# Decoder layer: layernorm and cross-attention query steps split into separately scheduled plan items, and double-buffered staging for the FFN weight split

A Trainium2 kernel in raw Bass, reviewed for correctness before it was run.

## The reference

~~~python
import numpy as np
import jax
import jax.numpy as jnp
def _softmax(x, axis=-1):
    return jax.nn.softmax(x, axis=axis)
def _gelu(x):
    return jax.nn.gelu(x, approximate=True)
def _silu(x):
    return jax.nn.silu(x)
def _sigmoid(x):
    return jax.nn.sigmoid(x)
def _layernorm(x, axis=-1, eps=1e-05):
    m = jnp.mean(x, axis=axis, keepdims=True)
    v = jnp.var(x, axis=axis, keepdims=True)
    return (x - m) / jnp.sqrt(v + eps)
def _scatter_add(tgt, idx, src, axis=0):
    return tgt.at[idx].add(src)
def _segment_sum(src, seg, n):
    return jax.ops.segment_sum(src, seg, n)
kernel_name = 'mk_decoder_postln_d1_seqx_r8_d7e14a'
def setup_inputs(seed: int=0):
    np.random.seed(seed)
    _w = jnp.asarray
    def _rec_inputs():
        import jax
        import jax.numpy as jnp
        _rk = jax.random.key(seed)
        x = 7.22e-05 + 1 * jax.random.normal(jax.random.fold_in(_rk, 1), (2, 512, 128), jnp.float32)
        _lenS = 512 - jax.random.randint(jax.random.fold_in(_rk, 7), (2,), 0, max(1, 512 // 4) + 1, jnp.int32)
        _lenS2 = 154 - jax.random.randint(jax.random.fold_in(_rk, 8), (2,), 0, max(1, 154 // 4) + 1, jnp.int32)
        _ctx_1024P = jax.random.normal(jax.random.fold_in(_rk, 11), (2, 16, 128), jnp.float32)
        _ctx_1024c = jax.random.dirichlet(jax.random.fold_in(_rk, 511), 0.3 * jnp.ones((16,), jnp.float32), (2, 154))
        _ctx_1024t = jnp.einsum('bsk,bkd->bsd', _ctx_1024c, _ctx_1024P)
        _ctx_1024t = _ctx_1024t * jax.lax.rsqrt(jnp.mean(jnp.square(_ctx_1024t)) + 1e-12) * 0.953939
        ctx_1024 = -1.39393e-06 + 0.999914 * (_ctx_1024t + 0.3 * jax.random.normal(jax.random.fold_in(_rk, 611), (2, 154, 128), jnp.float32))
        return (x, ctx_1024)
    x, ctx_1024 = _rec_inputs()
    def _L0_attn_setup():
        import jax, jax.numpy as jnp
        import numpy as np
        B, M, D, H = (2, 256, 128, 16)
        def _rope(x):
            b, m, d = x.shape
            i = jnp.arange(d // 2, dtype=jnp.float32)
            theta = 10000.0 ** (-2.0 * (i - 1.0) / d)
            ang = jnp.arange(m, dtype=jnp.float32)[:, None] * theta[None, :]
            c, s = (jnp.cos(ang), jnp.sin(ang))
            xe, xo = (x[..., 0::2], x[..., 1::2])
            ye = xe * c + xo * s
            yo = -xe * s + xo * c
            return jnp.stack([ye, yo], axis=-1).reshape(b, m, d)
        key = jax.random.key(seed)
        ks = jax.random.split(key, 8)
        w = lambda k, shape: jax.random.normal(k, shape, jnp.float32) * 0.02
        return {'x': jax.random.normal(ks[0], (B, M, D), jnp.float32), 'wq': w(ks[1], (D, D)), 'wk': w(ks[2], (D, D)), 'wv': w(ks[3], (D, D)), 'in_proj_w': w(ks[4], (3 * D, D)), 'in_proj_b': w(ks[5], (3 * D,)), 'out_w': w(ks[6], (D, D)), 'out_b': w(ks[7], (D,))}
    _L0_attn_all = _L0_attn_setup()
    _L0_attn_in = {k: v for k, v in _L0_attn_all.items() if k in ('wq', 'wk', 'wv', 'in_proj_w', 'in_proj_b', 'out_w', 'out_b')}
    del _L0_attn_all
    def _L0_xattn_setup():
        import jax, jax.numpy as jnp
        import numpy as np
        DIM = 128
        N_HEADS = 16
        HEAD_DIM = DIM // N_HEADS
        GAMMA = 10.0
        def larope_cos_sin(seq_len, gamma, head_dim):
            inv_freq = 1.0 / 10000.0 ** (jnp.arange(0, head_dim, 2, dtype=jnp.float32) / head_dim)
            t = jnp.arange(seq_len, dtype=jnp.float32)
            freqs = jnp.outer(gamma * (t / seq_len), inv_freq)
            emb = jnp.concatenate([freqs, freqs], axis=-1)
            return (jnp.cos(emb), jnp.sin(emb))
        def apply_rope(x, cos, sin):
            d = x.shape[-1] // 2
            x1, x2 = (x[..., :d], x[..., d:])
            c = cos[None, None, :, :d]
            s = sin[None, None, :, :d]
            return jnp.concatenate([x1 * c - x2 * s, x1 * s + x2 * c], axis=-1)
        key = jax.random.key(seed)
        ks = jax.random.split(key, 11)
        B, Lq, Lk = (4, 256, 128)
        std = 1.0 / np.sqrt(DIM)
        inp = {'query': jax.random.normal(ks[0], (B, Lq, DIM), dtype=jnp.float32), 'key': jax.random.normal(ks[1], (B, Lk, DIM), dtype=jnp.float32), 'value': jax.random.normal(ks[2], (B, Lk, DIM), dtype=jnp.float32), 'Wq': jax.random.normal(ks[3], (DIM, DIM), dtype=jnp.float32) * std, 'bq': jnp.zeros((DIM,), dtype=jnp.float32), 'Wk': jax.random.normal(ks[4], (DIM, DIM), dtype=jnp.float32) * std, 'bk': jnp.zeros((DIM,), dtype=jnp.float32), 'Wv': jax.random.normal(ks[5], (DIM, DIM), dtype=jnp.float32) * std, 'bv': jnp.zeros((DIM,), dtype=jnp.float32), 'Wo': jax.random.normal(ks[6], (DIM, DIM), dtype=jnp.float32) * std, 'bo': jnp.zeros((DIM,), dtype=jnp.float32)}
        return inp
    _L0_xattn_all = _L0_xattn_setup()
    _L0_xattn_in = {k: v for k, v in _L0_xattn_all.items() if k in ('Wq', 'bq', 'Wk', 'bk', 'Wv', 'bv', 'Wo', 'bo')}
    del _L0_xattn_all
    def _L0_ffn_setup():
        import jax, jax.numpy as jnp
        import numpy as np
        TOP_K = 2
        key = jax.random.key(seed)
        k0, k1, k2, k3, k4 = jax.random.split(key, 5)
        B, S, H, I, E = (1, 512, 128, 256, 8)
        hidden_states = jax.random.normal(k0, (B, S, H), dtype=jnp.float32)
        wg = jax.random.normal(k1, (E, H), dtype=jnp.float32) * 0.02
        w1 = jax.random.normal(k2, (E, I, H), dtype=jnp.float32) * 0.02
        w3 = jax.random.normal(k3, (E, I, H), dtype=jnp.float32) * 0.02
        w2 = jax.random.normal(k4, (E, H, I), dtype=jnp.float32) * 0.02
        return {'hidden_states': hidden_states, 'wg': wg, 'w1': w1, 'w3': w3, 'w2': w2}
    _L0_ffn_all = _L0_ffn_setup()
    _L0_ffn_in = {k: v for k, v in _L0_ffn_all.items() if k in ('wg', 'w1', 'w3', 'w2')}
    del _L0_ffn_all
    return {'x': x, 'ctx_1024': ctx_1024, 'L0_attn_wq': _L0_attn_in['wq'], 'L0_attn_wk': _L0_attn_in['wk'], 'L0_attn_wv': _L0_attn_in['wv'], 'L0_attn_in_proj_w': _L0_attn_in['in_proj_w'], 'L0_attn_in_proj_b': _L0_attn_in['in_proj_b'], 'L0_attn_out_w': _L0_attn_in['out_w'], 'L0_attn_out_b': _L0_attn_in['out_b'], 'L0_xattn_Wq': _L0_xattn_in['Wq'], 'L0_xattn_bq': _L0_xattn_in['bq'], 'L0_xattn_Wk': _L0_xattn_in['Wk'], 'L0_xattn_bk': _L0_xattn_in['bk'], 'L0_xattn_Wv': _L0_xattn_in['Wv'], 'L0_xattn_bv': _L0_xattn_in['bv'], 'L0_xattn_Wo': _L0_xattn_in['Wo'], 'L0_xattn_bo': _L0_xattn_in['bo'], 'L0_ffn_wg': _L0_ffn_in['wg'], 'L0_ffn_w1': _L0_ffn_in['w1'], 'L0_ffn_w3': _L0_ffn_in['w3'], 'L0_ffn_w2': _L0_ffn_in['w2']}
def reference(x, ctx_1024, L0_attn_wq, L0_attn_wk, L0_attn_wv, L0_attn_in_proj_w, L0_attn_in_proj_b, L0_attn_out_w, L0_attn_out_b, L0_xattn_Wq, L0_xattn_bq, L0_xattn_Wk, L0_xattn_bk, L0_xattn_Wv, L0_xattn_bv, L0_xattn_Wo, L0_xattn_bo, L0_ffn_wg, L0_ffn_w1, L0_ffn_w3, L0_ffn_w2):
    import jax
    import jax.numpy as jnp
    def _L0_attn_ref(x, wq, wk, wv, in_proj_w, in_proj_b, out_w, out_b):
        import jax, jax.numpy as jnp
        import numpy as np
        B, M, D, H = (2, 256, 128, 16)
        def _rope(x):
            b, m, d = x.shape
            i = jnp.arange(d // 2, dtype=jnp.float32)
            theta = 10000.0 ** (-2.0 * (i - 1.0) / d)
            ang = jnp.arange(m, dtype=jnp.float32)[:, None] * theta[None, :]
            c, s = (jnp.cos(ang), jnp.sin(ang))
            xe, xo = (x[..., 0::2], x[..., 1::2])
            ye = xe * c + xo * s
            yo = -xe * s + xo * c
            return jnp.stack([ye, yo], axis=-1).reshape(b, m, d)
        b, m, d = x.shape
        h = H
        hd = d // h
        q = _rope(x @ wq.T)
        k = _rope(x @ wk.T)
        v = _rope(x @ wv.T)
        wqi, wki, wvi = jnp.split(in_proj_w, 3, axis=0)
        bqi, bki, bvi = jnp.split(in_proj_b, 3, axis=0)
        qh = (q @ wqi.T + bqi).reshape(b, m, h, hd)
        kh = (k @ wki.T + bki).reshape(b, m, h, hd)
        vh = (v @ wvi.T + bvi).reshape(b, m, h, hd)
        scores = jnp.einsum('bqhd,bkhd->bhqk', qh, kh) / jnp.sqrt(jnp.float32(hd))
        causal = jnp.tril(jnp.ones((m, m), dtype=bool))
        scores = jnp.where(causal, scores, jnp.float32(-jnp.inf))
        attn = jax.nn.softmax(scores, axis=-1)
        o = jnp.einsum('bhqk,bkhd->bqhd', attn, vh).reshape(b, m, d)
        return o @ out_w.T + out_b
    def _L0_xattn_ref(query, key, value, Wq, bq, Wk, bk, Wv, bv, Wo, bo):
        import jax, jax.numpy as jnp
        import numpy as np
        DIM = 128
        N_HEADS = 16
        HEAD_DIM = DIM // N_HEADS
        GAMMA = 10.0
        def larope_cos_sin(seq_len, gamma, head_dim):
            inv_freq = 1.0 / 10000.0 ** (jnp.arange(0, head_dim, 2, dtype=jnp.float32) / head_dim)
            t = jnp.arange(seq_len, dtype=jnp.float32)
            freqs = jnp.outer(gamma * (t / seq_len), inv_freq)
            emb = jnp.concatenate([freqs, freqs], axis=-1)
            return (jnp.cos(emb), jnp.sin(emb))
        def apply_rope(x, cos, sin):
            d = x.shape[-1] // 2
            x1, x2 = (x[..., :d], x[..., d:])
            c = cos[None, None, :, :d]
            s = sin[None, None, :, :d]
            return jnp.concatenate([x1 * c - x2 * s, x1 * s + x2 * c], axis=-1)
        B, Lq, _ = query.shape
        Lk = key.shape[1]
        scale = HEAD_DIM ** (-0.5)
        def proj(x, W, b, L):
            y = x @ W.T + b
            return y.reshape(B, L, N_HEADS, HEAD_DIM).transpose(0, 2, 1, 3)
        q = proj(query, Wq, bq, Lq)
        k = proj(key, Wk, bk, Lk)
        v = proj(value, Wv, bv, Lk)
        q_cos, q_sin = larope_cos_sin(Lq, GAMMA, HEAD_DIM)
        k_cos, k_sin = larope_cos_sin(Lk, GAMMA, HEAD_DIM)
        q = apply_rope(q, q_cos, q_sin)
        k = apply_rope(k, k_cos, k_sin)
        scores = jnp.einsum('bhqd,bhkd->bhqk', q, k) * scale
        attn = jax.nn.softmax(scores, axis=-1)
        out = jnp.einsum('bhqk,bhkd->bhqd', attn, v)
        out = out.transpose(0, 2, 1, 3).reshape(B, Lq, DIM)
        return out @ Wo.T + bo
    def _L0_ffn_ref(hidden_states, wg, w1, w3, w2):
        import jax, jax.numpy as jnp
        import numpy as np
        TOP_K = 2
        orig_shape = hidden_states.shape
        H = orig_shape[-1]
        E = wg.shape[0]
        x = hidden_states.reshape(-1, H)
        router_logits = x @ wg.T
        probs = jax.nn.softmax(router_logits, axis=-1)
        topk_w, topk_idx = jax.lax.top_k(probs, TOP_K)
        topk_w = topk_w / jnp.sum(topk_w, axis=-1, keepdims=True)
        expert_w = jnp.sum(jax.nn.one_hot(topk_idx, E, dtype=x.dtype) * topk_w[..., None], axis=1)
        h1 = jnp.einsum('th,eih->tei', x, w1)
        h3 = jnp.einsum('th,eih->tei', x, w3)
        y = jnp.einsum('tei,ehi->teh', jax.nn.silu(h1) * h3, w2)
        out = jnp.einsum('te,teh->th', expert_w, y)
        return out.reshape(orig_shape)
    x = _layernorm(x + _L0_attn_ref(x, L0_attn_wq, L0_attn_wk, L0_attn_wv, L0_attn_in_proj_w, L0_attn_in_proj_b, L0_attn_out_w, L0_attn_out_b), axis=-1)
    x = _layernorm(x + _L0_xattn_ref(x, ctx_1024, ctx_1024, L0_xattn_Wq, L0_xattn_bq, L0_xattn_Wk, L0_xattn_bk, L0_xattn_Wv, L0_xattn_bv, L0_xattn_Wo, L0_xattn_bo), axis=-1)
    x = _layernorm(x + _L0_ffn_ref(x, L0_ffn_wg, L0_ffn_w1, L0_ffn_w3, L0_ffn_w2), axis=-1)
    return x
_drawn_inputs = setup_inputs
def setup_inputs(seed=0):
    import zlib
    import numpy as np
    out = dict(_drawn_inputs(seed))
    spreads = {'L0_xattn_bq': (0.0, 0.378),
     'L0_xattn_bk': (0.0, 0.8),
     'L0_xattn_bv': (0.0, 0.1),
     'L0_xattn_bo': (0.0, 0.1)}
    factors = {'L0_attn_wq': 8.0,
     'L0_attn_wk': 8.0,
     'L0_attn_wv': 8.0,
     'L0_attn_in_proj_w': 8.0,
     'L0_attn_in_proj_b': 8.0,
     'L0_attn_out_w': 8.0,
     'L0_attn_out_b': 2.995,
     'L0_ffn_wg': 8.0,
     'L0_ffn_w1': 8.0,
     'L0_ffn_w3': 8.0,
     'L0_ffn_w2': 8.0}
    for name, (base, spread) in spreads.items():
        noise = np.random.default_rng([zlib.crc32(name.encode()), seed]).standard_normal(out[name].shape)
        drawn = base * np.exp(spread * noise) if base else spread * noise
        out[name] = jnp.asarray(drawn.astype(out[name].dtype))
    for name, factor in factors.items():
        out[name] = (out[name] * factor).astype(out[name].dtype)
    return out
~~~

## The kernel before

This version passed the check below.

Parts that the change does not touch are left out, as marked.

~~~python
import numpy as np
import concourse.bass as bass
from concourse import mybir
from contextlib import ExitStack
FP32 = mybir.dt.float32
BF16 = mybir.dt.bfloat16
FP32R = mybir.dt.float32r
U32 = mybir.dt.uint32
ALU = mybir.AluOpType
ACT = mybir.ActivationFunctionType
AX = mybir.AxisListType
B, S, D = 2, 512, 128
SC = 154
H, HD = 16, 8
G = 4
NG = H // G
QT = S // 128
E, I = 8, 256
FT = E * I // 128
WC = 4
PARTS = 3
ROWS = PARTS * PARTS * HD
KR = 96
SCP = 160
TAIL = SC - 128
NEG = -1e30
SCALE = float(np.float32(HD) ** np.float32(-0.5))
EPS = 1e-5
NU = 2 * B * NG
W_A = {n: i for i, n in enumerate(["wq", "wk", "wv", "iq", "iqs", "ik", "iks", "iv", "ivs", "out"])}
W_X = {n: i for i, n in enumerate(["q", "qs", "k", "ks", "v", "o"])}
C_CA, C_SA, C_CQ, C_SQ = 0, S, 2 * S, 3 * S
C_CK, C_SK = 4 * S, 4 * S + SC
C_ID = 4 * S + 2 * SC
C_IOTA = C_ID + 128
C_POW = C_IOTA + E
NC32 = C_POW + QT
H_ID, H_MA, H_MB, H_SEL = 0, 128, 256, 384
# ... lines 39 to 41 left out
def a_banks(u):
    if unit(u)[0] == 0:
        out = []
        for i in range(QT):
            n = min(G, QT // (i + 1)) if i < 2 else 1
            for j in range(0, G, n):
                out.append(([(i, j + k) for k in range(n)], 128 * (i + 1)))
        return out
    blocks = [(i, j) for i in range(QT) for j in range(G)]
    return [(blocks[k:k + 3], SC) for k in range(0, QT * G, 3)]
def b_banks(u):
    if unit(u)[0] == 0:
        out = [[(0, j, 0)] for j in range(G)]
        out += [[(1, j, 0), (3, j, S - 128)] for j in range(G)]
        out += [[(2, j, 0), (2, j + 1, 256)] for j in range(0, G, 2)]
        return out
    return [[(0, j, 0)] for j in range(G)] + [[(1, None, 0)]]
def masks(u, kt):
    return 2 * QT * u + {0: 2, 1: 4, 3: 6, 2: 8}[kt]
def a_base(u):
    return sum(len(a_banks(v)) for v in range(u))
def b_base(u):
    return sum(len(b_banks(v)) for v in range(u))
P = dict(second=3.0, pace=4.0, ctx=40.0, gap=8.0, stack=6.0, mt=1.5, b=8.0, bc=6.0, pv=1.0,
         w1=65.0, w3=115.0, w2=60.0)
def make_plan():
    items = []
    n = [0]
    def at(t, kind, *args):
        items.append((t, n[0], kind, args))
        n[0] += 1
    for b in range(B):
        t = -20.0 if b == 0 else P["second"]
        d = 1.0 if b == 0 else P["pace"]
        at(t, "U", b, "q")
        at(t + d, "U", b, "k")
        at(t + 2 * d, "H", b, "q")
        at(t + 3 * d, "H", b, "k")
        at(t + 3 * d + 0.1, "SPLIT", b, "q"); at(t + 3 * d + 0.2, "SPLIT", b, "k")
        at(t + 3 * d + 0.3, "STACK", 0, b)
        at(t + 4 * d, "U", b, "v")
        at(t + 5 * d, "VH", b)
# ... lines 84 to 86 left out
    at(P["ctx"] + 1, "CV")
    start, bt_end, stacked = 0.0, 0.0, {}
    for u in range(NU):
        st, b, g = unit(u)
        na = len(a_banks(u))
        nb = len(b_banks(u))
        if st == 1 and g == 0:
            start = max(start + (P["gap"] if b == 0 else 0), stacked[b] + P["stack"])
        width = max(na, nb)
        for k in range(na):
            at(start + k, "A", u, k)
        at(start + na + P["mt"], "MT", u)
        bt = max(start + na + (P["b"] if st == 0 else P["bc"]), bt_end)
        bt_end = bt + width
        step = width / nb
        for k in range(nb):
            at(bt + (k + 1) * step - 0.7, "B", u, k)
        if st == 0:
# ... lines 105 to 107 left out
            at(bt + 10 * step, "MK", u, 2)
            at(bt + 5 * step + P["pv"], "PV", u, 0)
            at(bt + 9 * step + P["pv"], "PV", u, 1)
            at(bt + 9.1 * step + P["pv"], "PV", u, 3)
            at(bt + 10.5 * step + P["pv"], "PV", u, 2)
        else:
            at(bt + 4.5 * step + P["pv"], "PV", u, 0)
            at(bt + 5.5 * step + P["pv"], "PV", u, 1)
        at(bt + width + P["pv"] + 1.5, "POC", u)
        at(bt + width + P["pv"] + 3, "OT", u)
        if g == NG - 1:
            t = bt + width + P["pv"] + 4.5
            at(t, "ONT", st, b)
            at(t + 0.7, "OP", st, b)
            at(t + 0.9, "LN", st, b)
            at(t + 3.5, "XT", st, b)
            if st == 0:
                at(t + 4.5, "CQ", b)
                at(t + 4.6, "STACK", 1, b)
                stacked[b] = t + 4.6
            else:
                at(t + 4.5, "LG", b)
                at(t + 5.2, "GATE", b)
                at(t + 7.5, "WT", b)
        if u == NU - 1:
            end = bt + width + P["pv"] + 2
        start += width
    at(P["w2"], "W2")
    for c in range(2 * WC):
        t = (P["w1"] if c < WC else P["w3"]) + 6 * (c % WC)
        at(t - 5, "WD", c)
        at(t, "WS", c)
    for b in range(B):
        for e in range(E):
            at(end + FT * b + 2 * e - 1.6, "BC", b, e)
        for f in range(FT):
            at(end + FT * b + f, "F1", b, f)
            at(end + FT * b + f + 2.6, "F2", b, f)
        t = end + FT * (b + 1) + 2
        at(t, "YE", b)
        at(t + 0.1, "YT", b)
        at(t + 0.2, "LN", 2, b)
        at(t + 0.3, "OUT", b)
    items.sort(key=lambda x: (x[0], x[1]))
    return [(kind, args) for _, _, kind, args in items]
PLAN = make_plan()
JOBS = {"U": 1, "H": 1, "VH": 1, "CK": 2, "CV": 1, "MT": 1, "OT": 1, "ONT": 1, "OP": 1, "XT": 1,
        "CQ": 2, "LG": 1, "WT": 1, "BC": 1, "YT": 1}
def job_numbers():
    numbers, n = {}, 0
    for item in PLAN:
        if item[0] in JOBS:
            numbers[item] = n
            n += JOBS[item[0]]
    return numbers
JOB = job_numbers()
def layer_kernel(nc, xt_d, x_d, ctxt_d, wa_d, wx_d, wg_d, bcol_d, brow_d, c32_d, c16_d, tail_d, w1_d, w3_d, w2_d, out_d):
    scr_q = nc.dram_tensor("scr_q", [2 * B, NG, PARTS, 32, S], BF16, kind="Internal").ap()
    scr_k = nc.dram_tensor("scr_k", [B, NG, PARTS, 32, S], BF16, kind="Internal").ap()
    scr_c = nc.dram_tensor("scr_c", [B, NG, PARTS, 32, SCP], BF16, kind="Internal").ap()
    ctx = ExitStack()
    with ctx:
        def sb(name, shape, dt=FP32):
            return ctx.enter_context(nc.sbuf_tensor(name, shape, dt))
        def sem(name):
            return ctx.enter_context(nc.semaphore(name))
# ... lines 174 to 184 left out
        kst = []
        wparts = []
        for b in range(B):
            early = nc.sbuf_tensor(f"kst{b}", [KR, H, S], BF16)
            kst.append(early.__enter__())
            early.__exit__(None, None, None)
            wparts.append([sb(f"w{2 * b + 1}{p}", [128, FT * 128], FP32R) for p in ("high", "low")])
        kstc = sb("kstc", [KR, B, H, SCP], BF16)
        early = nc.sbuf_tensor("ab", [128, 2, 2, S], FP32)
# ... lines 194 to 200 left out
        early = nc.sbuf_tensor("v0", [128, QT, H, 32], FP32)
        v_sb = [early.__enter__()]
        early.__exit__(None, None, None)
        w2 = sb("w2", [128, FT * 128])
        v_sb.append(sb("v1", [128, QT, H, 32]))
        vc_sb = sb("vc_sb", [128, B, H, 32])
        vblk = sb("vblk", [128, B, NG, G, 32])
        negm = sb("negm", [128, 2, QT, G])
        mres = sb("mres", [128, 2, QT, G])
        mpart = sb("mpart", [128, 2, QT, PARTS, G], BF16)
        mrow = sb("mrow", [PARTS * G, 2, S], BF16)
        prob = sb("prob", [128, 2, 5 * S])
        early = nc.sbuf_tensor("prob_more", [128, 2, 5 * S], FP32)
        prob_more = early.__enter__()
        early.__exit__(None, None, None)
        silu = sb("silu", [128, 2, S])
        gated = sb("gated", [128, 2, S])
        wbc = sb("wbc", [128, 2, S])
        hid = sb("hid", [128, 4, S])
        stage = sb("stage", [128, FT * 128 // WC])
        po_sb = sb("po_sb", [128, 2, S])
        rec = sb("rec", [128, 2, QT, G])
        onorm = sb("onorm", [128, QT, D])
        ot_sb = sb("ot_sb", [128, S])
        z = sb("z", [128, QT, D])
        stats = sb("stats", [128, QT, 6])
        mv = sb("mv", [128, QT, 2])
        rstd = sb("rstd", [128, QT])
        top = sb("top", [128, QT, 8])
        tix = sb("tix", [128, QT, 8], U32)
        gsm = sb("gsm", [128, 6, QT])
        gw = sb("gw", [128, 3, QT, E])
        gpart = sb("gpart", [128, QT, PARTS, E], BF16)
        gT = part[0:PARTS * E, 0, 0:B, :]
        yT = ot_sb[:, :]
        ident = c32[:, C_ID:C_ID + 128]
        iden16 = c16[:, H_ID:H_ID + 128]
        psA = [ctx.enter_context(nc.psum_tensor(f"psA{i}", [128, 512], FP32)) for i in range(2)]
        psB = [ctx.enter_context(nc.psum_tensor(f"psB{i}", [128, 512], FP32)) for i in range(2)]
        psO = [ctx.enter_context(nc.psum_tensor(f"psO{i}", [128, 512], FP32)) for i in range(2)]
        psJ = [ctx.enter_context(nc.psum_tensor(f"psJ{i}", [128, 512], FP32)) for i in range(2)]
        s_in = [sem(f"s_in{i}") for i in range(4)]
        s_iq = sem("s_iq")
        s_turn = sem("s_turn")
# ... lines 245 to 261 left out
        s_a = sem("s_a")
        s_ar = sem("s_ar")
        s_mp = sem("s_mp")
        s_mr = [sem("s_mr0"), sem("s_mr1")]
        s_b = sem("s_b")
        s_e = sem("s_e")
        s_mk = sem("s_mk")
        s_pv = sem("s_pv")
        s_po = sem("s_po")
        s_mv = sem("s_mv")
        s_rs = sem("s_rs")
        s_x = sem("s_x")
        s_gd = sem("s_gd")
        s_ge = sem("s_ge")
        s_gw = sem("s_gw")
        s_w2 = sem("s_w2")
        s_wh = sem("s_wh")
        s_wl = sem("s_wl")
        s_xh = sem("s_xh")
        s_sg = sem("s_sg")
        s_h1 = sem("s_h1")
        s_h3 = sem("s_h3")
        s_si = sem("s_si")
        s_gg = sem("s_gg")
        s_y = sem("s_y")
        s_yT = sem("s_yT")
        s_out = sem("s_out")
        s_dve = sem("s_dve")
        s_pool = sem("s_pool")
        block = ctx.enter_context(nc.Block())
        def job_done(eng, *item):
            n = JOB[(item[0], item[1:])] + JOBS[item[0]] - 1
            eng.wait_ge(j_done[n % 2], n // 2 + 1)
        def wait_stacks(eng, st, b, g):
            eng.wait_ge(s_st[2 * st + b][g], 16 * (6 if st == 0 else 3))
            if st == 0:
                eng.wait_ge(s_tail[b], 16 * 4)
            else:
                eng.wait_ge(s_ck, 16 * B * PARTS)
                eng.wait_ge(s_tail[B], 16 * 2 * B)
        def prob_at(u, kt, j):
            if unit(u)[0] == 0:
                half = (prob, prob_more)[j // 2]
                base = j % 2 * 1280 + [0, 512, 1024, 896][kt]
                return half[:, u % 2, base:base + S - 128 * kt]
            n = j if kt == 0 else G
            return prob[:, u % 2, n * S:(n + 1) * S]
        @block.sync
        def _(sp):
            def tails(b):
                for h in range(0, H, 8):
                    sp.dma_start(qst[ROWS:KR, b, h:h + 8, :],
                                 bass.AP(tail_d.tensor, 0, [[2 * S, KR - ROWS], [0, 8], [1, S]])).then_inc(s_tail[b], 16)
                    sp.dma_start(kst[b][ROWS:KR, h:h + 8, :],
                                 bass.AP(tail_d.tensor, S, [[2 * S, KR - ROWS], [0, 8], [1, S]])).then_inc(s_tail[b], 16)
            sp.dma_start(xT[:, 0, :], xt_d[:, 0, :]).then_inc(s_in[0], 16)
            sp.dma_start(wa[:, 0:3, :], wa_d[:, 0:3, :]).then_inc(s_in[0], 16)
            sp.dma_start(wa[:, 3:7, :], wa_d[:, 3:7, :]).then_inc(s_iq, 16)
            tails(0)
# ... lines 321 to 332 left out
            for kind, args in PLAN:
# ... lines 334 to 337 left out
                elif kind == "SPLIT":
# ... lines 339 to 342 left out
                    sp.wait_ge(s_p3, n + 1)
                    dst = (scr_k if w == "k" else scr_q)[b]
                    for a in range(PARTS):
                        sp.dma_start(dst[:, a, :, :], part[:, n % 2, a, :]).then_inc(s_sw[n], 16)
                elif kind == "STACK" and args[0] == 0:
                    _, b = args
                    sp.wait_ge(s_sw[2 * b], 16 * PARTS)
# ... lines 350 to 356 left out
                elif kind == "STACKCK":
# ... lines 358 to 364 left out
                    for b in range(B):
                        for a in range(PARTS):
# ... lines 367 to 369 left out
                            sp.dma_start(dst, src).then_inc(s_ck, 16)
                elif kind == "STACK":
                    _, b = args
                    sp.wait_ge(s_cp1, b + 2)
                    sp.wait_ge(s_cp2, b + 2)
                    sp.wait_ge(s_cp3, b + 2)
                    for a in range(PARTS):
                        sp.dma_start(scr_q[2 + b][:, a, :, :], part[:, b, a, :]).then_inc(s_sw[5 + b], 16)
                    sp.wait_ge(s_e, b_base(NG * (b + 1)))
                    sp.dma_start(qst[ROWS:ROWS + PARTS, b, :, :],
                                 bass.AP(tail_d.tensor, 0, [[2 * S, PARTS], [0, H], [1, S]])).then_inc(s_sw[5 + b], 16)
                    sp.wait_ge(s_sw[5 + b], 16 * (PARTS + 1))
                    for g in range(NG):
                        q_rows(1, b, g)
                elif kind == "MT":
                    u, = args
                    st, b, g = unit(u)
                    job_done(sp, "MT", u)
                    sp.dma_start(qst[ROWS:ROWS + PARTS, b, G * g:G * g + G, :], mrow[:, u % 2, :]).then_inc(s_mr[u % 2], 16)
                elif kind == "WD":
                    c, = args
                    if c > 0:
                        sp.wait_ge(s_wl, c)
                    cols = slice(c % WC * (FT * 128 // WC), (c % WC + 1) * (FT * 128 // WC))
                    sp.dma_start(stage[:, :], (w1_d, w3_d)[c // WC][:, cols]).then_inc(s_in[2], 16)
                elif kind == "W2":
                    sp.wait_ge(s_pv, NG)
                    sp.dma_start(w2[:, :], w2_d).then_inc(s_w2, 16)
                elif kind == "OUT":
                    b, = args
                    sp.wait_ge(s_x, 4 + b + 1)
                    sp.dma_start(out_d[b].rearrange("(i p) d -> p i d", p=128), x_tok[:, b, :, :]).then_inc(s_out, 16)
            sp.wait_ge(s_out, 16 * B)
        @block.gpsimd
        def _(pool):
            steps = [0]
            def link(ins):
                steps[0] += 1
                ins.then_inc(s_pool, 1)
                pool.wait_ge(s_pool, steps[0])
            pool.dma_start(brow[:, :, :], bass.AP(brow_d.tensor, 0, [[0, 128], [1, 512]])).then_inc(s_row, 16)
            pool.dma_start(x_tok[:, :, :, :], x_d.rearrange("b (i p) d -> p b i d", p=128)).then_inc(s_in[3], 16)
            link(nc.gpsimd.memset(partc[:, :, :, :], 0.0))
            link(nc.gpsimd.memset(v_sb[0][:, :, :, :], 0.0))
            nc.gpsimd.memset(v_sb[0][:, :, :, HD:HD + 1], 1.0).then_inc(s_zero, 1)
            pool.wait_ge(s_in[3], 16)
            pool.wait_ge(s_row, 16)
            nc.gpsimd.tensor_tensor(x_tok[:, :, :, :].rearrange("p b i d -> p (b i) d"),
                                    x_tok[:, :, :, :].rearrange("p b i d -> p (b i) d"),
                                    brow[:, 1:2, :].to_broadcast([128, B * QT, D]), ALU.add).then_inc(s_xb, 1)
            link(nc.gpsimd.memset(v_sb[1][:, :, :, :], 0.0))
            nc.gpsimd.memset(v_sb[1][:, :, :, HD:HD + 1], 1.0).then_inc(s_zero, 1)
            link(nc.gpsimd.memset(vc_sb[:, :, :, :], 0.0))
            nc.gpsimd.memset(vc_sb[:, :, :, HD:HD + 1], 1.0).then_inc(s_zero, 1)
            link(nc.gpsimd.memset(vblk[:, :, :, :, :], 0.0))
            for j in range(G):
                nc.gpsimd.memset(vblk[32 * j:32 * j + TAIL, :, :, j, HD:HD + 1], 1.0).then_inc(s_zero, 1)
                pool.wait_ge(s_zero, 3 + j + 1)
            for kind, args in PLAN:
                if kind == "A":
# ... lines 430 to 434 left out
                    if u >= 2:
                        job_done(pool, "MT", u - 2)
                    link(nc.gpsimd.tensor_copy(mpart[:, p, :, 0, :], negm[:, p, :, :]))
                    link(nc.gpsimd.tensor_tensor(mres[:, p, :, :], negm[:, p, :, :], mpart[:, p, :, 0, :], ALU.subtract))
                    link(nc.gpsimd.tensor_copy(mpart[:, p, :, 1, :], mres[:, p, :, :]))
                    nc.gpsimd.tensor_tensor(mpart[:, p, :, 2, :], mres[:, p, :, :], mpart[:, p, :, 1, :],
                                            ALU.subtract).then_inc(s_mp, 1)
                elif kind == "MK":
                    u, kt = args
                    need = {0: 4, 1: 8, 3: 8, 2: 10}[kt]
                    pool.wait_ge(s_e, b_base(u) + need)
                    base = [0, 512, 1024, 896][kt]
                    for half in (prob, prob_more):
                        diag = half[:, u % 2, :].rearrange("p (j c) -> p j c", j=2)[:, :, base:base + 128]
                        nc.gpsimd.affine_select(out=diag, in_=diag, pattern=[[0, 2], [1, 128]], compare_op=ALU.is_ge, fill=0.0,
                                                base=0, channel_multiplier=-1).then_inc(s_mk, 1)
                elif kind == "WS":
                    c, = args
                    cols = slice(c % WC * (FT * 128 // WC), (c % WC + 1) * (FT * 128 // WC))
                    pool.wait_ge(s_wh, c + 1)
                    nc.gpsimd.tensor_tensor(wparts[c // WC][1][:, cols], stage[:, :], wparts[c // WC][0][:, cols].bitcast(FP32),
                                            ALU.subtract).then_inc(s_wl, 1)
                elif kind == "F1":
                    b, f = args
                    n = FT * b + f
                    pool.wait_ge(s_si, n + 1)
                    job_done(pool, "BC", b, f // 2)
                    if n >= 2:
                        pool.wait_ge(s_gg, n - 1)
                    nc.gpsimd.tensor_tensor(gated[:, n % 2, :], silu[:, n % 2, :], wbc[:, (E * b + f // 2) % 2, :],
                                            ALU.mult).then_inc(s_sg, 1)
                elif kind == "LN":
                    st, b = args
                    n = 2 * st + b
                    pool.wait_ge(s_mv, n + 1)
                    link(nc.gpsimd.tensor_scalar(mv[:, :, 1], mv[:, :, 1], EPS, None, ALU.add))
                    nc.gpsimd.tensor_tensor(rstd[:, :], mv[:, :, 1], c32[:, C_POW:C_POW + QT], ALU.pow).then_inc(s_rs, 1)
        @block.tensor
        def _(pe):
# ... lines 474 to 477 left out
            for item in PLAN:
                kind, args = item
                if kind == "U":
                    b, w = args
                    if w == "q":
                        if b == 0:
                            pe.wait_ge(s_in[0], 16 * 2)
                        else:
                            pe.wait_ge(s_x1, 16)
                    ps = bank(JOB[item])
# ... lines 488 to 498 left out
                elif kind == "VH":
                    b, = args
                    n = 3 * b + 2
                    if b == 0:
                        pe.wait_ge(s_in[1], 16 * 6)
                    ps = bank(JOB[item])
                    job_done(pe, "U", b, "v")
# ... lines 506 to 524 left out
                elif kind == "A":
                    u, k = args
                    st, b, g = unit(u)
                    if k == 0:
                        wait_stacks(pe, st, b, g)
                        if u == 0:
                            pe.wait_ge(s_in[1], 16 * 6)
                    n = a_base(u) + k
                    if n >= 2:
# ... lines 534 to 536 left out
                    for m, (i, j) in enumerate(blocks):
                        h = G * g + j
                        keys = kst[b][:, h, 0:width] if st == 0 else kstc[:, b, h, 0:SC]
                        last = nc.tensor.matmul(ps[:, m * width:(m + 1) * width], qst[:, b, h, 128 * i:128 * i + 128], keys,
                                                start=m == 0, stop=st == 1 and m == len(blocks) - 1, skip_group_check=True)
# ... lines 542 to 555 left out
                elif kind == "B":
# ... lines 557 to 572 left out
                    elif blocks[0][0] == 0:
                        h = G * g + blocks[0][1]
                        nc.tensor.matmul(ps[:, :], kstc[:, b, h, 0:128], qst[:, b, h, :], start=True, stop=True).then_inc(s_b, 1)
                    else:
                        for j in range(G):
                            h = G * g + j
# ... lines 579 to 581 left out
                elif kind == "PV":
# ... lines 583 to 602 left out
                    elif kt == 0:
                        for j in range(G):
                            nc.tensor.matmul(po[32 * j:32 * j + 32, :], vc_sb[:, b, G * g + j, :], prob_at(u, 0, j),
                                             start=True, stop=False, skip_group_check=True)
                    else:
                        nc.tensor.matmul(po[:, :], vblk[:, b, g, :, :].rearrange("p j c -> p (j c)"), prob_at(u, 1, None),
                                         start=False, stop=True, skip_group_check=True).then_inc(s_pv, 1)
# ... lines 610 to 623 left out
                elif kind == "OP":
                    st, b = args
                    ps = bank(JOB[item])
                    job_done(pe, "ONT", st, b)
                    w = wa[:, W_A["out"], :] if st == 0 else wx[:, W_X["o"], :]
                    for i in range(QT):
                        last = nc.tensor.matmul(ps[:, 128 * i:128 * i + 128], ot_sb[:, 128 * i:128 * i + 128], w, start=True, stop=True)
# ... lines 631 to 665 left out
                elif kind == "F1":
                    b, f = args
                    n = FT * b + f
                    cols = slice(128 * f, 128 * f + 128)
                    if n == 0:
                        pe.wait_ge(s_wl, 2 * WC)
                    if n < 2:
                        pe.wait_ge(s_ar, a_base(NU))
# ... lines 674 to 676 left out
                    for w, ps, done in ((0, psA, s_h1), (1, psB, s_h3)):
                        if n >= 2:
                            pe.wait_ge((s_si, s_gg)[w], n - 1)
                        high, low = wparts[w]
                        nc.tensor.matmul(ps[n % 2][:, :], high[:, cols], x_high[:, b, :], start=True, stop=False)
                        nc.tensor.matmul(ps[n % 2][:, :], high[:, cols], x_low[:, b, :], start=False, stop=False)
                        nc.tensor.matmul(ps[n % 2][:, :], low[:, cols], x_high[:, b, :], start=False, stop=True).then_inc(done, 1)
                elif kind == "F2":
                    b, f = args
                    n = FT * b + f
                    if f == 0:
                        pe.wait_ge(s_po, NU)
                        pe.wait_ge(s_w2, 16)
                    pe.wait_ge(s_gg, n + 1)
                    nc.tensor.matmul(psO[b][:, :], w2[:, 128 * f:128 * f + 128], hid[:, n % 4, :], start=f == 0,
                                     stop=f == FT - 1).then_inc(s_y, 1)
                elif kind == "YT":
                    b, = args
# ... lines 695 to 700 left out
        def _(act):
# ... lines 702 to 707 left out
            act.dma_start(bcol[:, :], bcol_d).then_inc(s_iq, 16)
            act.dma_start(wa[:, 7:10, :], wa_d[:, 7:10, :]).then_inc(s_in[1], 16)
            act.dma_start(c16[:, :], c16_d).then_inc(s_in[1], 16)
            act.dma_start(ctxt[:, :, :], ctxt_d).then_inc(s_in[1], 16)
            act.dma_start(wx[:, :, :], wx_d).then_inc(s_in[1], 16)
            act.dma_start(wg[:, :], wg_d).then_inc(s_in[1], 16)
            act.dma_start(c32[:, 2 * S:], c32_d[:, 2 * S:]).then_inc(s_in[1], 16)
            for item in PLAN:
                kind, args = item
                if kind == "H":
# ... lines 718 to 725 left out
                    job_done(act, "H", b, w)
                    nc.scalar.activation(part[:, n % 2, 1, :], rest[:, n % 2, :], ACT.Copy).then_inc(s_p2, 1)
                elif kind == "CK":
                    act.wait_ge(s_cres, 1)
                    nc.scalar.activation(partc[:, 0, :, 0:SC], rest[:, 0, 0:B * SC].rearrange("p (b t) -> p b t", b=B),
                                         ACT.Copy).then_inc(s_cp1, 1)
                    act.wait_ge(s_cres, 2)
                    nc.scalar.activation(partc[:, 1, :, 0:SC], rest[:, 1, 0:B * SC].rearrange("p (b t) -> p b t", b=B),
                                         ACT.Copy).then_inc(s_cp2, 1)
                elif kind == "CQ":
                    b, = args
                    if b == 0:
                        act.wait_ge(s_sw[2], 16 * PARTS)
                        act.wait_ge(s_sw[3], 16 * PARTS)
                    act.wait_ge(s_cres, 2 * b + 3)
                    nc.scalar.activation(part[:, b, 0, :], rest[:, 0, :], ACT.Copy).then_inc(s_cp1, 1)
                    act.wait_ge(s_cres, 2 * b + 4)
                    nc.scalar.activation(part[:, b, 1, :], rest[:, 1, :], ACT.Copy).then_inc(s_cp2, 1)
                elif kind == "MT":
                    u, = args
                    ps = bank(JOB[item])
                    if u >= 2:
                        act.wait_ge(s_mr[u % 2], 16 * (u // 2))
                    free(JOB[item], nc.scalar.activation(mrow[:, u % 2, :], ps[0:PARTS * G, 0:256].bitcast(BF16), ACT.Copy))
                elif kind == "B":
                    u, k = args
                    st, b, g = unit(u)
                    n = b_base(u) + k
                    if k == 0 and u >= 2:
                        act.wait_ge(s_pv, u - 1)
                    act.wait_ge(s_b, n + 1)
                    ps = psB[n % 2]
                    if st == 0:
# ... lines 759 to 763 left out
                        elif kt == 1:
                            half, c = (prob, prob_more)[j // 2], j % 2 * 1280
                            dst, src = half[:, u % 2, c + 512:c + 1024], ps[:, :]
                        else:
                            dst, src = prob_at(u, 0, j), ps[:, :]
                    else:
                        kt, j, _ = b_banks(u)[k][0]
                        dst, src = prob_at(u, kt, j), ps[:, :]
                    nc.scalar.activation(dst, src, ACT.Exp, scale=SCALE).then_inc(s_e, 1)
                elif kind == "POC":
                    u, = args
                    act.wait_ge(s_pv, u + 1)
                    if u >= 2:
                        job_done(act, "OT", u - 2)
                    nc.scalar.activation(po_sb[:, u % 2, :], psO[u % 2][:, :], ACT.Copy).then_inc(s_po, 1)
                elif kind == "ONT":
                    st, b = args
                    ps = bank(JOB[item])
                    if (st, b) != (0, 0):
                        job_done(act, "OP", *divmod(2 * st + b - 1, 2))
                    free(JOB[item], nc.scalar.activation(ot_sb[:, :], ps[:, :], ACT.Copy))
                elif kind == "XT":
                    st, b = args
                    ps = bank(JOB[item])
                    if st == 1:
                        nc.scalar.activation(xT[:, b, :], ps[:, :], ACT.Copy)
                        nc.scalar.activation(x_high[:, b, :], ps[:, :], ACT.Copy).then_inc(s_xh, 1)
                    else:
                        free(JOB[item], nc.scalar.activation(xT[:, b, :], ps[:, :], ACT.Copy))
                elif kind == "WS":
                    c, = args
                    cols = slice(c % WC * (FT * 128 // WC), (c % WC + 1) * (FT * 128 // WC))
                    act.wait_ge(s_in[2], 16 * (c + 1))
                    act.wait_ge(s_e, b_base(NG * (c // WC + 1)))
                    nc.scalar.activation(wparts[c // WC][0][:, cols], stage[:, :], ACT.Copy).then_inc(s_wh, 1)
                elif kind == "BC":
                    b, e = args
                    n = E * b + e
                    if n == 0:
                        act.wait_ge(s_pv, B * NG)
                    if n >= 2:
                        act.wait_ge(s_sg, 2 * (n - 1))
                    ps = bank(JOB[item])
                    free(JOB[item], nc.scalar.activation(wbc[:, n % 2, :], ps[:, :], ACT.Copy))
                elif kind == "WT":
                    b, = args
                    ps = bank(JOB[item])
                    if b == 0:
                        act.wait_ge(s_sw[6], 16 * (PARTS + 1))
                    free(JOB[item], nc.scalar.activation(gT[:, b, :], ps[0:PARTS * E, 0:256].bitcast(BF16), ACT.Copy))
                elif kind == "GATE":
                    b, = args
                    act.wait_ge(s_gd, b + 1)
                    nc.scalar.activation(gsm[:, 3, :], gsm[:, 2, :], ACT.Exp).then_inc(s_ge, 1)
                elif kind == "F1":
                    b, f = args
                    n = FT * b + f
                    act.wait_ge(s_h1, n + 1)
                    if n >= 2:
                        act.wait_ge(s_sg, n - 1)
                    nc.scalar.activation(silu[:, n % 2, :], psA[n % 2][:, :], ACT.Silu).then_inc(s_si, 1)
                elif kind == "YE":
                    b, = args
                    act.wait_ge(s_y, FT * (b + 1))
                    if b == 1:
                        job_done(act, "YT", 0)
                    nc.scalar.activation(yT, psO[b][:, :], ACT.Copy).then_inc(s_yT, 1)
        @block.vector
        def _(dve):
# ... lines 833 to 842 left out
            for item in PLAN:
# ... lines 844 to 930 left out
                elif kind in ("OP", "YT"):
                    st, b = args if kind == "OP" else (2, args[0])
                    ps = bank(JOB[item])
                    if st == 0:
                        dve.wait_ge(s_xb, 1)
                    res = x_tok[:, b, :, :]
                    ins = nc.vector.tensor_tensor(z[:, :, :], ps[:, :].rearrange("p (i d) -> p i d", i=QT), res, ALU.add)
                    free(JOB[item], ins)
                    dve.wait_ge(j_done[JOB[item] % 2], JOB[item] // 2 + 1)
                    if st == 1:
                        link(nc.vector.tensor_tensor(z[:, :, :], z[:, :, :], brow[:, 3:4, :].to_broadcast([128, QT, D]), ALU.add))
                elif kind == "LN":
                    st, b = args
                    n = 2 * st + b
                    for i in range(QT):
                        last = nc.vector.bn_stats(stats[:, i, :], z[:, i, :])
                    link(last)
                    for i in range(QT):
                        last = nc.vector.bn_aggr(mv[:, i, :], stats[:, i, :])
                    last.then_inc(s_mv, 1)
                    dve.wait_ge(s_rs, n + 1)
                    for i in range(QT):
                        last = nc.vector.tensor_scalar(x_tok[:, b, i, :], z[:, i, :], mv[:, i, 0:1], rstd[:, i:i + 1], ALU.subtract, ALU.mult)
                    last.then_inc(s_x, 1)
                elif kind == "CQ":
                    b, = args
                    n = JOB[item]
                    for k, c in enumerate((C_CQ, C_SQ)):
                        ps = bank(n + k)
                        if k == 0:
                            dve.wait_ge(s_cp2, b + 1)
                        ins = nc.vector.scalar_tensor_tensor(out=rest[:, k, :], in0=ps[:, :], scalar=bcol[:, 2 + k:3 + k],
                                                             in1=c32[:, c:c + S], op0=ALU.add, op1=ALU.mult)
                        free(n + k, ins)
                    dve.wait_ge(j_done[n % 2], n // 2 + 1)
                    dve.wait_ge(j_done[(n + 1) % 2], (n + 1) // 2 + 1)
                    nc.vector.tensor_tensor(rest[:, 0, :], rest[:, 0, :], rest[:, 1, :], ALU.add).then_inc(s_cres, 1)
                    dve.wait_ge(s_cres, 2 * b + 3)
                    dve.wait_ge(s_cp1, b + 2)
                    nc.vector.tensor_tensor(rest[:, 1, :], rest[:, 0, :], part[:, b, 0, :], ALU.subtract).then_inc(s_cres, 1)
                    dve.wait_ge(s_cres, 2 * b + 4)
                    dve.wait_ge(s_cp2, b + 2)
                    nc.vector.tensor_tensor(part[:, b, 2, :], rest[:, 1, :], part[:, b, 1, :], ALU.subtract).then_inc(s_cp3, 1)
                elif kind == "GATE":
                    b, = args
                    job = JOB[("LG", (b,))]
                    ps = bank(job)
                    lg = ps[:, 0:QT * E].rearrange("p (i e) -> p i e", i=QT)
                    for i in range(QT):
                        last = nc.vector.max(top[:, i, :], lg[:, i, :])
                    link(last)
                    for i in range(QT):
                        last = nc.vector.max_index(tix[:, i, :], top[:, i, :], lg[:, i, :])
                    free(job, last)
                    dve.wait_ge(j_done[job % 2], job // 2 + 1)
                    first, second = gsm[:, 0, :], gsm[:, 1, :]
# ... lines 987 to 1011 left out
                elif kind == "F1":
                    b, f = args
                    n = FT * b + f
                    dve.wait_ge(s_sg, n + 1)
                    dve.wait_ge(s_h3, n + 1)
# ... lines 1017 to 1019 left out
_ATTN_Q = [8 * (4 * (p // 32) + p % 4) + p % 32 // 4 for p in range(128)]
# ... lines 1021 to 1056 left out
def kernel(**inputs):
# ... lines 1058 to 1071 left out
    arrays = {
# ... lines 1073 to 1075 left out
        "c32": c32, "c16": c16, "tail": tail,
        "w1": a["L0_ffn_w1"].reshape(E * I, D).T, "w3": a["L0_ffn_w3"].reshape(E * I, D).T,
        "w2": a["L0_ffn_w2"].transpose(0, 2, 1).reshape(FT, 128, D).transpose(1, 0, 2).reshape(128, FT * D),
    }
    arrays = {k: np.ascontiguousarray(v) for k, v in arrays.items()}
    nc = bacc.Bacc("TRN2", target_bir_lowering=False, num_devices=1)
    args = [nc.dram_tensor(k + "_dram", v.shape, mybir.dt.from_np(v.dtype), kind="ExternalInput").ap() for k, v in arrays.items()]
    out = nc.dram_tensor("out_dram", (B, S, D), FP32, kind="ExternalOutput").ap()
# ... lines 1084 to 1087 left out
~~~

## The change

The change aims to stop engines idling inside long plan items. The layernorm's final scale moves to a later item, `LNX`, and the three-way bf16 split of the cross-attention query becomes `CQ`, `CQ2` and `CQ3`, so the vector and scalar engines can run other work while they wait on each other. The FFN weight loader gets a two-slot `stage` with one DMA semaphore per slot, so the next chunk loads while the current one is split into high and low parts. New plan parameters set the lead and spacing of these items.

~~~diff
--- before.py
+++ after.py
@@ -62,9 +62,9 @@
     return sum(len(a_banks(v)) for v in range(u))
 def b_base(u):
     return sum(len(b_banks(v)) for v in range(u))
 P = dict(second=3.0, pace=4.0, ctx=40.0, gap=8.0, stack=6.0, mt=1.5, b=8.0, bc=6.0, pv=1.0,
-         w1=65.0, w3=115.0, w2=60.0)
+         w1=65.0, w3=115.0, w2=60.0, wlead=9.0, wstep=6.0, ln=2.5, cq=1.2)
 def make_plan():
     items = []
     n = [0]
     def at(t, kind, *args):
@@ -119,13 +119,16 @@
             t = bt + width + P["pv"] + 4.5
             at(t, "ONT", st, b)
             at(t + 0.7, "OP", st, b)
             at(t + 0.9, "LN", st, b)
+            at(t + P["ln"], "LNX", st, b)
             at(t + 3.5, "XT", st, b)
             if st == 0:
                 at(t + 4.5, "CQ", b)
-                at(t + 4.6, "STACK", 1, b)
-                stacked[b] = t + 4.6
+                at(t + 4.5 + P["cq"], "CQ2", b)
+                at(t + 4.5 + 2 * P["cq"], "CQ3", b)
+                at(t + 4.5 + 2 * P["cq"], "STACK", 1, b)
+                stacked[b] = t + 4.5 + 2 * P["cq"]
             else:
                 at(t + 4.5, "LG", b)
                 at(t + 5.2, "GATE", b)
                 at(t + 7.5, "WT", b)
@@ -133,10 +136,10 @@
             end = bt + width + P["pv"] + 2
         start += width
     at(P["w2"], "W2")
     for c in range(2 * WC):
-        t = (P["w1"] if c < WC else P["w3"]) + 6 * (c % WC)
-        at(t - 5, "WD", c)
+        t = (P["w1"] if c < WC else P["w3"]) + P["wstep"] * (c % WC)
+        at(t - P["wlead"], "WD", c)
         at(t, "WS", c)
     for b in range(B):
         for e in range(E):
             at(end + FT * b + 2 * e - 1.6, "BC", b, e)
@@ -146,8 +149,9 @@
         t = end + FT * (b + 1) + 2
         at(t, "YE", b)
         at(t + 0.1, "YT", b)
         at(t + 0.2, "LN", 2, b)
+        at(t + 0.25, "LNX", 2, b)
         at(t + 0.3, "OUT", b)
     items.sort(key=lambda x: (x[0], x[1]))
     return [(kind, args) for _, _, kind, args in items]
 PLAN = make_plan()
@@ -216,9 +220,9 @@
         silu = sb("silu", [128, 2, S])
         gated = sb("gated", [128, 2, S])
         wbc = sb("wbc", [128, 2, S])
         hid = sb("hid", [128, 4, S])
-        stage = sb("stage", [128, FT * 128 // WC])
+        stage = sb("stage", [128, 2, FT * 128 // WC])
         po_sb = sb("po_sb", [128, 2, S])
         rec = sb("rec", [128, 2, QT, G])
         onorm = sb("onorm", [128, QT, D])
         ot_sb = sb("ot_sb", [128, S])
@@ -273,8 +277,9 @@
         s_x = sem("s_x")
         s_gd = sem("s_gd")
         s_ge = sem("s_ge")
         s_gw = sem("s_gw")
+        s_wd = [sem("s_wd0"), sem("s_wd1")]
         s_w2 = sem("s_w2")
         s_wh = sem("s_wh")
         s_wl = sem("s_wl")
         s_xh = sem("s_xh")
@@ -387,12 +392,12 @@
                     job_done(sp, "MT", u)
                     sp.dma_start(qst[ROWS:ROWS + PARTS, b, G * g:G * g + G, :], mrow[:, u % 2, :]).then_inc(s_mr[u % 2], 16)
                 elif kind == "WD":
                     c, = args
-                    if c > 0:
-                        sp.wait_ge(s_wl, c)
+                    if c >= 2:
+                        sp.wait_ge(s_wl, c - 1)
                     cols = slice(c % WC * (FT * 128 // WC), (c % WC + 1) * (FT * 128 // WC))
-                    sp.dma_start(stage[:, :], (w1_d, w3_d)[c // WC][:, cols]).then_inc(s_in[2], 16)
+                    sp.dma_start(stage[:, c % 2, :], (w1_d, w3_d)[c // WC][:, cols]).then_inc(s_wd[c % 2], 16)
                 elif kind == "W2":
                     sp.wait_ge(s_pv, NG)
                     sp.dma_start(w2[:, :], w2_d).then_inc(s_w2, 16)
                 elif kind == "OUT":
@@ -451,9 +456,9 @@
                 elif kind == "WS":
                     c, = args
                     cols = slice(c % WC * (FT * 128 // WC), (c % WC + 1) * (FT * 128 // WC))
                     pool.wait_ge(s_wh, c + 1)
-                    nc.gpsimd.tensor_tensor(wparts[c // WC][1][:, cols], stage[:, :], wparts[c // WC][0][:, cols].bitcast(FP32),
+                    nc.gpsimd.tensor_tensor(wparts[c // WC][1][:, cols], stage[:, c % 2, :], wparts[c // WC][0][:, cols].bitcast(FP32),
                                             ALU.subtract).then_inc(s_wl, 1)
                 elif kind == "F1":
                     b, f = args
                     n = FT * b + f
@@ -738,8 +743,10 @@
                         act.wait_ge(s_sw[2], 16 * PARTS)
                         act.wait_ge(s_sw[3], 16 * PARTS)
                     act.wait_ge(s_cres, 2 * b + 3)
                     nc.scalar.activation(part[:, b, 0, :], rest[:, 0, :], ACT.Copy).then_inc(s_cp1, 1)
+                elif kind == "CQ2":
+                    b, = args
                     act.wait_ge(s_cres, 2 * b + 4)
                     nc.scalar.activation(part[:, b, 1, :], rest[:, 1, :], ACT.Copy).then_inc(s_cp2, 1)
                 elif kind == "MT":
                     u, = args
@@ -792,11 +799,11 @@
                         free(JOB[item], nc.scalar.activation(xT[:, b, :], ps[:, :], ACT.Copy))
                 elif kind == "WS":
                     c, = args
                     cols = slice(c % WC * (FT * 128 // WC), (c % WC + 1) * (FT * 128 // WC))
-                    act.wait_ge(s_in[2], 16 * (c + 1))
+                    act.wait_ge(s_wd[c % 2], 16 * (c // 2 + 1))
                     act.wait_ge(s_e, b_base(NG * (c // WC + 1)))
-                    nc.scalar.activation(wparts[c // WC][0][:, cols], stage[:, :], ACT.Copy).then_inc(s_wh, 1)
+                    nc.scalar.activation(wparts[c // WC][0][:, cols], stage[:, c % 2, :], ACT.Copy).then_inc(s_wh, 1)
                 elif kind == "BC":
                     b, e = args
                     n = E * b + e
                     if n == 0:
@@ -947,8 +954,11 @@
                     link(last)
                     for i in range(QT):
                         last = nc.vector.bn_aggr(mv[:, i, :], stats[:, i, :])
                     last.then_inc(s_mv, 1)
+                elif kind == "LNX":
+                    st, b = args
+                    n = 2 * st + b
                     dve.wait_ge(s_rs, n + 1)
                     for i in range(QT):
                         last = nc.vector.tensor_scalar(x_tok[:, b, i, :], z[:, i, :], mv[:, i, 0:1], rstd[:, i:i + 1], ALU.subtract, ALU.mult)
                     last.then_inc(s_x, 1)
@@ -964,11 +974,15 @@
                         free(n + k, ins)
                     dve.wait_ge(j_done[n % 2], n // 2 + 1)
                     dve.wait_ge(j_done[(n + 1) % 2], (n + 1) // 2 + 1)
                     nc.vector.tensor_tensor(rest[:, 0, :], rest[:, 0, :], rest[:, 1, :], ALU.add).then_inc(s_cres, 1)
+                elif kind == "CQ2":
+                    b, = args
                     dve.wait_ge(s_cres, 2 * b + 3)
                     dve.wait_ge(s_cp1, b + 2)
                     nc.vector.tensor_tensor(rest[:, 1, :], rest[:, 0, :], part[:, b, 0, :], ALU.subtract).then_inc(s_cres, 1)
+                elif kind == "CQ3":
+                    b, = args
                     dve.wait_ge(s_cres, 2 * b + 4)
                     dve.wait_ge(s_cp2, b + 2)
                     nc.vector.tensor_tensor(part[:, b, 2, :], rest[:, 1, :], part[:, b, 1, :], ALU.subtract).then_inc(s_cp3, 1)
                 elif kind == "GATE":
~~~

## The check

The check is the build for the chip, then a run in the instruction-level simulator with its race detector on. The run must end, and the outputs must be finite and agree with the reference within bounds. The ways it can end:

A. it passes
B. a data race: two accesses to the same memory (SBUF, PSUM or DRAM) that nothing orders, a PSUM bank conflict among them
C. a semaphore race: a wait that different increments can meet, or an increment or clear that is not ordered with a wait and can change what the wait sees
D. deadlock or hang: instructions wait on each other for ever, whether the build finds the cycle, the simulator stops, or the run times out
E. NaN or inf turns up in an output or on the way
F. wrong values: finite, but they differ from the reference by more than the check allows
G. a read of memory that was never written or still holds another tile's data, or an access out of bounds
H. the build refuses the kernel: no space, an operand or instruction that the hardware rules do not allow, or a check of the builder such as low-precision accumulation
I. the chip stops the program with an error

## The review, before the run

**Stage slots.** SP writes `stage[:, c % 2, :]`; ACT and Pool read it.
- Chunk c+2 reuses chunk c's slot. Its `sp.wait_ge(s_wl, c - 1)` is then `s_wl >= c+1`, meaning Pool finished `WS` c. Pool itself waited `s_wh >= c+1`, so both readers are done.
- `s_wd[c % 2]` receives 16 per DMA, and ACT waits `16 * (c // 2 + 1)`. For c=4 that is 48, from chunks 0, 2 and 4. For c=7 it is 64, from chunks 1, 3, 5 and 7.
- Two DMAs are never in flight on one of these semaphores, because the next on that slot follows ACT's wait through `s_wh` and `s_wl`. No partial counts can mix.
- The first load now runs at 56, during self-attention. `prob_more` takes 20480 bytes. `silu`, `gated`, `wbc` and `hid` together take exactly 20480, so `stage` starts after that overlay.

**Plan order and deadlock.** Stage-0 units are 11 wide and stage-1 units are 6.
- For stage 0, the `t` values are 68.5 and 112.5. `stacked[1]` is 119.4, so unit 12 starts at 125.4 and `end` is 164.4.
- `WD` falls at 56, 62, 68, 74 and 106, 112, 118, 124. `WS` falls at 65, 71, 77, 83 and 115, 121, 127, 133. Every `WD` wait names a `WS` earlier in the plan.
- `W2` at 60 waits for a `PV` at about 64.55, as before. Of the items the change moves, only `WD` 1 sits behind it on SP, and nothing before 71 needs that chunk.
- ACT's `s_e` wait for the weight overlay on `kst` is met at about 62.3 and 106.3, before `WS` 0 and 4.
- `CQ3` and `STACK` share one time expression; the tie goes to `CQ3`, which is inserted first. `STACK` also waits `s_cp1`, `s_cp2` and `s_cp3`.

**LN and LNX.** `z`, `mv` and `rstd` now stay live from t+0.9 to t+2.5.
- The next writer of `z` is another `OP` or `YT`, tens of plan units later. Pool overwrites `rstd` only after the next `s_mv`.
- `LNX` keeps `dve.wait_ge(s_rs, n + 1)`, and Pool's step is still under `LN`.
- `XT` at t+3.5 follows `LNX`. `OUT` at t+0.3 follows it at t+0.25, with `s_x >= 4 + b + 1`.
- For stage 1, b=1, `F1` items interleave around `LNX` at `end`+5. Pool reaches `LN` at `end`+3.4, before the `F1` at `end`+4, so there is no cycle.

**CQ split.** `s_cres` stands at 2 after `CK`. `CQ` raises it to 2b+3 and `CQ2` to 2b+4.
- ACT's `CQ2` needs DVE's `CQ2`, which needs ACT's `CQ` through `s_cp1`. DVE's `CQ3` needs ACT's `CQ2` through `s_cp2`. This is acyclic.
- `rest` has no other user near 73–75.4 or 117–119.4; `CK` is near 40 and `H` is early. `CQ` for b=1 still waits `s_cp2 >= 2`.
- `part` is reused by `gT` only at about 145, behind `s_sw[6]`.
- Both `psJ` jobs are still freed inside `CQ`, so the job counts hold. The new kinds are not in `JOBS`.

**Same-engine ordering.** Each moved vector instruction kept the semaphore wait in front of it.

**Space (least trusted place).** `stage` grows from 2048 to 4096 bytes per partition. Summing the visible tensors and inferring the omitted ones gives about 212.2 thousand bytes. The Trainium skill's SBUF page leaves about 208 KiB after the DMA scratch. It fits by roughly 700 bytes, and the inferred size of `c16` is the main uncertainty.

**Semaphores, shapes and numerics.** Two more semaphores should leave the total under the 256 on the core, of which some are reserved. Stage slices stay [128, 512]. The arithmetic is unchanged, so no new NaN or precision path appears.

Chances: A 88%, B 3%, C 1%, D 2%, E 0.5%, F 1%, G 0.5%, H 3.5%, I 0.5%.

Forecast: A.

## The result

The version passed the check.

## Which parts matter

Each of these was run through the same check:

- the change without its part at lines 391 to 455 (from `if c > 0:`) of the kernel before: was refused by the build ("AssertionError: in_.size() = 65536, out.size() = 131072 in_.shape = (128, 512), out.shape = (128, 2, 512) /   line 1098, in kernel: layer_kernel(nc, *args, out) /   line 314, in layer_kernel: @block.sync")
- the change without its part at lines 742 to 798 (from `act.wait_ge(s_cres, 2 * b + 4)`) of the kernel before: was refused by the build ("AssertionError: activation free size mismatch: AP[0] has 512 elements per partition, AP[1] has 1024 elements per partition /   line 1096, in kernel: layer_kernel(nc, *args, out) /   line 705, in layer_kernel: @block.scalar")

## Why

**The two stage slots.** SP fills `stage[:, c % 2, :]`, ACT rounds it into the high part, and Pool subtracts to make the low part. Reuse is ordered by `sp.wait_ge(s_wl, c - 1)`. Chunk c overwrites the slot of chunk c-2, and c-1 increments of `s_wl` mean that Pool has finished chunks 0 to c-2. Pool had waited `pool.wait_ge(s_wh, c + 1)`, so ACT has finished reading too. A wait for `c - 2` would let the load land under Pool's read.

**One semaphore per slot.** Two loads may now be in flight. ACT waits `act.wait_ge(s_wd[c % 2], 16 * (c // 2 + 1))`: chunks 0, 2, 4, 6 need 16, 32, 48, 64 on the first, and chunks 1, 3, 5, 7 need the same on the second. The next load on a slot follows Pool's release, so no two loads in flight share a semaphore. Keeping `16 * (c + 1)` on one shared semaphore would be unsafe, because increments of chunk c+1 could fill the count for chunk c; the Trainium skill's page "DMA: Bandwidth & Descriptors" reports that. Not run.

**Plan order of the loads.** `WD` falls at 56, 62, 68, 74, 106, 112, 118 and 124, and `WS` at 65, 71, 77, 83, 115, 121, 127 and 133. The load at 68 needs the `WS` at 65, the one at 74 needs 71, and so on to 124, which needs 121. No `WD` or `WS` waits for a later item; `W2` at 60, which sits among the loads on SP, waits for a `PV` at about 64.55, as it did before the change. A lead larger than two steps would put a `WD` before the `WS` it waits for. SP would then sit at that wait with its later stacks and `MT` copies behind it.

**The query split.** `s_cres` is 2 after `CK`. DVE's `CQ` makes it 2b+3, which releases ACT's first copy. That copy raises `s_cp1` to b+2 and releases DVE's `CQ2`, which makes `s_cres` 2b+4. ACT's `CQ2` then raises `s_cp2` to b+2 and releases `CQ3`, and `CQ3` raises `s_cp3`. The chain only goes forward through the plan. `rest` is rewritten for the second batch only after `dve.wait_ge(s_cp2, b + 1)`, so both ACT copies of it are done. `STACK` has the same time as `CQ3` but was inserted later, and it waits on all three semaphores. Had `CQ3` been left out of the plan, SP would wait on `s_cp3` for ever. Both job banks are still freed inside `CQ`.

**The layernorm split.** `z`, `mv` and `rstd` now live from `LN` to `LNX`. The plan places each `LNX` before the next `LN` and before the next `OP` or `YT`, and DVE's waits in between order its reads of `z` and `mv` before the new writes. Pool writes `rstd`, and the variance column of `mv`, again only after the next `s_mv`. The wait `dve.wait_ge(s_rs, n + 1)` moved along with the reads. Left out, nothing in the final layernorm would order DVE's read of `rstd` with Pool's write, nor its read of the mean in `mv[:, i, 0:1]` with its own `bn_aggr`; Pool writes only the other column of `mv`.

**What the runs decide.** The pass covers the whole change, capacity included. Both left-out runs were refused over the new shape of `stage`: SP's load had 65536 against 131072, and ACT's copy had 512 against 1024 elements per partition. They show that SP's load and ACT's copy do not build without the slot index; Pool's read was not reached. They say nothing on the waits or the split items, because the build stopped first. The SBUF margin and any gain in time are not shown.

## On a chip

The Trainium skill's page "ScalarE: Activation LUTs" gives a measured error of up to 165 ULP for exp. Whether the new item times remove idle time on a chip rests on nothing shown.

## The review in hindsight

The forecast of A was right. The step that decided it was counting each `s_wd` wait and each `s_wl` release per chunk, then setting every `WD` time beside the `WS` it needs. Tracing `s_cres` and the `s_cp` semaphores through `CQ`, `CQ2` and `CQ3` closed the other half.

One statement was loose. The review put the next writer of `z` "tens of plan units later". For the last cross-attention layernorm, `LNX` is at `end`+5 and the next writer is `YT` at `end`+18.1, about 13 units on. What protects `z` is the waits that DVE passes in between, whatever the distance. The SBUF margin of about 700 bytes was marked as inferred; the build confirms only that the tensors fit.

## What to carry to other kernels

When a single staging buffer becomes a ring, check three things together: the release wait reaches back by the number of slots, each slot has its own DMA semaphore with its count per slot, and every access carries the slot index. The two left-out runs show the build catching a missed index by shape; they did not test the waits. When a step is cut into scheduled items, lay out each engine's item order and check that every wait is met by an earlier item, or by a later one that nothing behind the wait holds up, and that no buffer kept live across the cut is written in between.
